# A change to a kernel

A Trainium2 kernel in raw Bass. Each change is traced through the code before it is run; then its result is given, and at the end why.

## The inputs

From the reference program:

~~~python
kernel_name = 'mk_seq_postln_d2_jaxref_r8_02b5e2'
~~~

The reference program's inputs, by name, type and shape:

~~~text
L0_attn_x: float32 [4, 256, 256]
L0_attn_wq: float32 [256, 256]
L0_attn_wk: float32 [256, 256]
L0_attn_wv: float32 [256, 256]
L0_attn_wo: float32 [256, 256]
L0_attn_fq1_w: float32 [16, 16]
L0_attn_fq1_b: float32 [16]
L0_attn_fq2_w: float32 [16, 16]
L0_attn_fq2_b: float32 [16]
L0_attn_fk1_w: float32 [16, 16]
L0_attn_fk1_b: float32 [16]
L0_attn_fk2_w: float32 [16, 16]
L0_attn_fk2_b: float32 [16]
L0_attn_norm_w: float32 [16]
L0_ffn_W_gate: float32 [16, 256]
L0_ffn_W_qkv: float32 [768, 256]
L1_attn_qkv_w: float32 [6144, 256]
L1_attn_out_w: float32 [256, 2048]
L1_attn_gate_w: float32 [2048, 256]
L1_attn_norm_w: float32 [2048]
L1_ffn_norm1_w: float32 [256]
L1_ffn_norm2_w: float32 [256]
L1_ffn_wq: float32 [256, 2048]
L1_ffn_wk: float32 [256, 512]
L1_ffn_wv: float32 [256, 512]
L1_ffn_wo: float32 [2048, 256]
L1_ffn_gate_w: float32 [256, 8]
L1_ffn_w1: float32 [8, 256, 512]
L1_ffn_w3: float32 [8, 256, 512]
L1_ffn_w2: float32 [8, 512, 256]
~~~

## The kernel

This version passes the check below. Parts that the changes do not touch are left out, as marked.

~~~python
from contextlib import ExitStack
import numpy as np
import concourse.bass as bass
from concourse import mybir
F32 = mybir.dt.float32
F32R = mybir.dt.float32r
BF16 = mybir.dt.bfloat16
ALU = mybir.AluOpType
ACT = mybir.ActivationFunctionType
X = mybir.AxisListType.X
P = 128
LEAD = 8
EPS = 1e-5
BATCH, SEQ, D = 4, 256, 256
TOK = BATCH * SEQ
NT = TOK // P
KD = D // P
TPB = SEQ // P
CAUSAL = 384
H0, HD0 = 16, 16
H1, HD1 = 32, 64
PAIRS = H1 // 2
HQ, HKV, HDQ = 16, 4, 128
GROUP = HQ // HKV
# ... lines 25 to 31 left out
class Core:
    def __init__(self, nc, dram, out, ctx):
        self.nc, self.dram, self.out, self.ctx = nc, dram, out, ctx
        self.ps = ctx.enter_context(nc.psum_tensor("ps", [P, 8, 512], F32))
# ... lines 36 to 52 left out
        self.xT = self.tile(ctx, "xT", [P, KD, TOK])
        self.xTh = self.tile(ctx, "xTh", [P, KD, TOK], F32R)
        self.xTl = self.tile(ctx, "xTl", [P, KD, TOK], F32R)
    def tile(self, ctx, name, shape, dt=F32):
        return ctx.enter_context(self.nc.sbuf_tensor(name, shape, dt))
    def sems(self, ctx, prefix, names):
        return [self.ctx.enter_context(self.nc.semaphore(f"{prefix}_{n}")) for n in names.split()]
# ... lines 60 to 64 left out
def need(eng, sem, value):
    if value > 0:
        eng.wait_ge(sem, value)
# ... lines 68 to 74 left out
def split_product(pe, out, wh, wl, xh, xl, ks):
    passes = [(wh, xl), (wl, xh), (wh, xh)]
    n = 0
    for k in ks:
        for w, x in passes:
            mm = pe.matmul(out, w(k), x(k), start=(n == 0), stop=(n == 3 * len(ks) - 1))
            n += 1
    return mm
# ... lines 83 to 85 left out
def layer0_linear_attention(c):
    nc, ps = c.nc, c.ps
# ... lines 88 to 90 left out
    with ExitStack() as ctx:
        def sb(name, shape, dt=F32):
            return c.tile(ctx, "a_" + name, shape, dt)
        w = sb("w", [P, 3, KD, D])
        wh = sb("wh", [P, 3, KD, D], F32R)
        wl = sb("wl", [P, 3, KD, D], F32R)
# ... lines 97 to 107 left out
        s_m = sb("s_m", [P, 8, CAUSAL])
# ... lines 109 to 120 left out
        zeroed, next_in, next_hi = c.sems(ctx, "a", "zeroed next_in next_hi")
# ... lines 122 to 146 left out
        def _(dve):
# ... lines 148 to 167 left out
            with dve.Fori(0, BATCH // SLOTS) as i:
# ... lines 169 to 204 left out
                def add(u):
# ... lines 206 to 381 left out
def normalise(c, tag, src, dst, rms=False, turned=None, weight=None, store=False, following=None, rms_too=None):
    nc, ps = c.nc, c.ps
    with ExitStack() as ctx:
        def sb(name, shape, dt=F32):
            return c.tile(ctx, f"{tag}_{name}", shape, dt)
# ... lines 387 to 417 left out
        def _(dve):
# ... lines 419 to 432 left out
            if rms_too is not None:
# ... lines 434 to 438 left out
                dve.tensor_scalar(rstd2[:], var[:], EPS, None, ALU.add).then_inc(var_ready, 1)
# ... lines 440 to 444 left out
                for t in range(NT):
                    dve.tensor_scalar(rms_too[:, t, :], src[:, t, :], mv[:, t, 0:1], var[:, t:t + 1], ALU.subtract, ALU.mult).then_inc(n_ready, 1)
            for t in range(NT if rms_too is None else 0):
                if rms:
                    dve.tensor_scalar(dst[:, t, :], src[:, t, :], rstd[:, t:t + 1], None, ALU.mult).then_inc(n_ready, 1)
                else:
                    dve.tensor_scalar(dst[:, t, :], src[:, t, :], mv[:, t, 0:1], rstd[:, t:t + 1], ALU.subtract, ALU.mult).then_inc(n_ready, 1)
            if turned in ("split", "both"):
                for n in range(4):
                    half, k = n // 2, n % 2
                    dve.wait_ge(hi_ready, so["hi_ready"] + n + 1)
                    cols = slice(half * 512, (half + 1) * 512)
                    if weight is None:
                        dve.tensor_tensor(c.xTl[:, k, cols], ps[:, n, :], c.xTh[:, k, cols].bitcast(F32), ALU.subtract).then_inc(lo_ready, 1)
                    else:
                        dve.scalar_tensor_tensor(c.xTl[:, k, cols], ps[:, n, :], wcol[:, k:k + 1], c.xTh[:, k, cols].bitcast(F32),
                                                 ALU.mult, ALU.subtract).then_inc(lo_ready, 1)
# ... lines 462 to 505 left out
def layer0_gated_attention(c, following):
    nc, ps = c.nc, c.ps
# ... lines 508 to 512 left out
    with ExitStack() as ctx:
        def sb(name, shape, dt=F32):
            return c.tile(ctx, "g_" + name, shape, dt)
        wh, wl = c.wh_gated, c.wl_gated
# ... lines 517 to 534 left out
        pool_sems = (padded,) = c.sems(ctx, "g", "padded")
        pe_sems = z_ps, lg_ps, kv_ps, q_ps, kT_ps, s_ps, t_ps, pv_ps, o_turned = c.sems(
            ctx, "g", "z_ps lg_ps kv_ps q_ps kT_ps s_ps t_ps pv_ps o_turned")
        dve_sems = z_ready, picked_ps, k_ready, copied, nm_ready, pT_ready, rs_ready, o_scaled, kT_copied, chain = c.sems(
            ctx, "g", "z_ready picked_ps k_ready copied nm_ready pT_ready rs_ready o_scaled kT_copied chain")
        act_sems = z_copied, e_ready, q_ready, kT_ready, p_ready, o_ready = c.sems(ctx, "g", "z_copied e_ready q_ready kT_ready p_ready o_ready")
# ... lines 541 to 556 left out
        def _(dve):
# ... lines 558 to 560 left out
            nmax, esum, emax, erec, top, first = (gstat[:, n] for n in range(6))
# ... lines 562 to 566 left out
            dve.tensor_tensor(z, logits, wide(nmax), ALU.add).then_inc(z_ready, 1)
# ... lines 568 to 573 left out
            link(dve.scalar_tensor_tensor(cand, eq, -16.0, c.iota.unsqueeze(1).broadcast_to((P, NT, H0)), ALU.mult, ALU.add))
            link(dve.tensor_reduce(first, cand, X, ALU.min))
            link(dve.tensor_tensor(one_hot, cand, wide(first), ALU.is_equal))
            link(dve.tensor_tensor(top_hot, one_hot, wide(top), ALU.mult))
            dve.wait_ge(padded, LEAD + 3)
            for t in range(NT):
                dve.wait_ge(kv_ps, LEAD + t + 1)
                kv = ps[:, 5 + t % 3, :].rearrange("p (a h d) -> p a h d", a=2, h=H0)
                dve.tensor_tensor(picked[:, 0], kv[:, 0], one_hot[:, t, :].unsqueeze(2).broadcast_to((P, H0, HD0)), ALU.mult)
                dve.tensor_tensor(picked[:, 1], kv[:, 1], top_hot[:, t, :].unsqueeze(2).broadcast_to((P, H0, HD0)), ALU.mult).then_inc(picked_ps, 1)
                dve.wait_ge(picked_ps, LEAD + t + 1)
                dve.tensor_reduce(v_pad[:, t, 0:HD0], picked[:, 1].rearrange("p h d -> p d h"), X, ALU.add)
                link(dve.tensor_reduce(k_tok[:, t, :], picked[:, 0].rearrange("p h d -> p d h"), X, ALU.add))
                for par in range(2):
                    dst = k_pad[:, t, par, :].rearrange("p (g r) -> p g r", g=4)[:, :, par * HD0:(par + 1) * HD0]
                    dve.tensor_copy(dst, k_tok[:, t, :].unsqueeze(1).broadcast_to((P, 4, HD0))).then_inc(k_ready, 1)
            dve.wait_ge(padded, LEAD + 4)
            for n in range(4):
                half, par = n // 2, n % 2
                dve.wait_ge(kT_ps, LEAD + n + 1)
                for g in range(2, 4) if half else ():
                    rows = slice(32 * g, 32 * g + 32)
                    dve.tensor_copy(k_rows[rows, 2 * g + par, half * 512:(half + 1) * 512], ps[rows, 1 + n, :]).then_inc(kT_copied, 1)
            with dve.Fori(0, BATCH // SLOTS) as i:
                dve.wait_ge(pv_ps, LEAD + QUADS * i)
                for u in range(SLOTS):
                    s = SLOTS * i + u
                    dve.tensor_scalar(q_T[:, u], q_all[:, :, bass.ds(s * SEQ, SEQ)], 1.0, None, ALU.mult)
                    dve.tensor_scalar(v_seq[:, u], v_pad[:, bass.ds(s * TPB, TPB), :], 1.0, None, ALU.mult).then_inc(copied, 1)
                for n in range(ITEMS + 9):
                    if n < ITEMS:
# ... lines 605 to 607 left out
                        dve.tensor_reduce(neg_max[:, n % 4, 1:2], ps[:, n % 3, P:CAUSAL], X, ALU.max, negate=True).then_inc(nm_ready, 1)
                    m = n - 3
                    if 0 <= m < ITEMS:
                        dve.wait_ge(t_ps, LEAD + ITEMS * i + m + 1)
                        dve.wait_ge(pv_ps, LEAD + QUADS * i + m // 4 - 1)
                        dve.tensor_copy(probsT[:, m % 8, :], ps[:, 3 + m % 2, 0:CAUSAL]).then_inc(pT_ready, 1)
                    for u in range(SLOTS):
                        for t, at in enumerate((22, 24)):
                            if n == H0 * u + at:
                                seq = TPB * (SLOTS * i + u) + t
# ... lines 618 to 621 left out
                                dve.tensor_tensor(o_tok[:, t], turned[:, :, 0:HD0], rsum[:, t, :].unsqueeze(2).broadcast_to((P, H0, HD0)), ALU.mult).then_inc(o_scaled, 1)
                                dve.wait_ge(o_scaled, LEAD + seq + 1)
                                tile = bass.ds(seq, 1)
                                dve.tensor_tensor(c.y[:, tile, :], o_tok[:, t].rearrange("p h d -> p (h d)").unsqueeze(1), c.x[:, tile, :], ALU.add)
        @block.scalar
        def _(act):
# ... lines 628 to 637 left out
            for n in range(4):
                half, par = n // 2, n % 2
                act.wait_ge(kT_ps, LEAD + n + 1)
                for g in range(2 if half else 4):
                    rows = slice(32 * g, 32 * g + 32)
                    act.activation(k_rows[rows, 2 * g + par, half * 512:(half + 1) * 512], ps[rows, 1 + n, :], ACT.Copy).then_inc(kT_ready, 1)
            with act.Fori(0, BATCH // SLOTS) as i:
                act.activation(table[:], c.iota[:, 0:1], ACT.Exp)
                for n in range(ITEMS + 5):
                    if n < ITEMS:
                        act.wait_ge(nm_ready, LEAD + ITEMS * i + n + 1)
                        act.wait_ge(t_ps, LEAD + ITEMS * i + n - 3)
                        for b, cols in enumerate((slice(0, P), slice(P, CAUSAL))):
                            ex = act.activation(probs[:, n % 4, cols], ps[:, n % 3, cols], ACT.Exp, bias=neg_max[:, n % 4, b:b + 1])
                        ex.then_inc(p_ready, 1)
                    for u in range(SLOTS):
                        for half, at in enumerate((12, 20)):
                            if n == H0 * u + at:
                                act.wait_ge(pv_ps, LEAD + QUADS * i + 4 * u + 2 * half + 2)
                                act.wait_ge(o_turned, LEAD + TPB * (SLOTS * i + u))
                                act.activation(o_sb[:, half, :], ps[:, 6 + half, :], ACT.Copy).then_inc(o_ready, 1)
        @block.tensor
        def _(pe):
            give_lead(pe, pe_sems)
            for n in range(2):
                half = slice(n * 512, (n + 1) * 512)
                split_product(pe, ps[0:H0, 5 + n, :], lambda k: wh[:, k, QKV:], lambda k: wl[:, k, QKV:],
                              lambda k: c.xTh[:, k, half], lambda k: c.xTl[:, k, half], range(KD)).then_inc(z_ps, 1)
            for n in range(4):
# ... lines 667 to 671 left out
                m, half = n // 2, slice(n % 2 * 512, (n % 2 + 1) * 512)
                split_product(pe, ps[:, 1 + n, :], lambda k: wh[:, k, m * P:(m + 1) * P], lambda k: wl[:, k, m * P:(m + 1) * P],
                              lambda k: c.xTh[:, k, half], lambda k: c.xTl[:, k, half], range(KD)).then_inc(q_ps, 1)
            for t in range(NT):
                tok = slice(t * P, (t + 1) * P)
                if t >= 3:
                    pe.wait_ge(picked_ps, LEAD + t - 2)
                split_product(pe, ps[:, 5 + t % 3, :], lambda k: c.xTh[:, k, tok], lambda k: c.xTl[:, k, tok],
                              lambda k: wh[:, k, D:QKV], lambda k: wl[:, k, D:QKV], range(KD)).then_inc(kv_ps, 1)
# ... lines 681 to 694 left out
            with pe.Fori(0, BATCH // SLOTS) as i:
                def scores(n):
# ... lines 697 to 702 left out
                    pe.matmul(bank[:, 0:CAUSAL], c.ident16[:], c.neg16[:], start=True, stop=False)
                    pe.matmul(bank[:, 0:P], q_T[:, u, m, 0:P], rows[:, bass.ds((SLOTS * i + u) * SEQ, P)], start=False, stop=False)
                    pe.matmul(bank[:, P:CAUSAL], q_T[:, u, m, P:SEQ], rows[:, bass.ds((SLOTS * i + u) * SEQ, SEQ)], start=False, stop=True).then_inc(s_ps, 1)
# ... lines 706 to 711 left out
                def values(quad):
# ... lines 713 to 719 left out
                    for q in range(4):
                        mm = pe.matmul(out[PAD * q:PAD * (q + 1), P:SEQ], v_seq[:, u, 1, :], probsT[:, (4 * quad + q) % 8, SEQ:CAUSAL],
                                       start=False, stop=True)
                    mm.then_inc(pv_ps, 1)
                def turn_outputs(u, t):
                    pe.wait_ge(o_ready, LEAD + 2 * (SLOTS * i + u) + 2)
                    pe.wait_ge(o_scaled, LEAD + TPB * (SLOTS * i + u) + t)
# ... lines 727 to 738 left out
                        if n - H0 * u in (21, 23):
                            turn_outputs(u, (n - H0 * u - 21) // 2)
class DecayWeights:
    PROJ = KD * 4 * P
    def __init__(self, c, ctx):
        def sb(name, shape, dt=F32):
            return c.tile(ctx, "d_" + name, shape, dt)
        self.c = c
# ... lines 747 to 770 stand in the diff
        qk = self.projections(self.stage[:, 0:self.PROJ], slice(0, 2 * P))
        wh, wl = self.wh[:, :, 0:2 * P], self.wl[:, :, 0:2 * P]
        pool.wait_ge(self.qk_in, 16 * (n + 1))
# ... lines 774 to 788 stand in the diff
        pool.tensor_tensor(self.wo[:], wo, norm_w, ALU.mult).then_inc(self.o_scaled, 1)
        pool.wait_ge(self.o_scaled, n + 1)
        pool.tensor_tensor(self.wo_hi[:], self.wo[:], self.nought[:].broadcast_to((P, D)), ALU.add).then_inc(self.o_high, 1)
        pool.wait_ge(self.o_high, n + 1)
# ... lines 793 to 805 stand in the diff
    HALF = TOK // 2
    STEPS = 2 * PAIRS
# ... lines 808 to 820 stand in the diff
        sq_sum = sb("sq_sum", [P, TOK])
        gated = sb("gated", [P, HALF])
        gated_hi = sb("gated_hi", [P, HALF], F32R)
        gated_lo = sb("gated_lo", [P, HALF], F32R)
        ones = sb("ones", [P, 1])
        stat = sb("stat", [P, 3, NT])
        first_keys = k_T[:].rearrange("p (b n) -> p b n", b=2)[:, :, 0:P]
        (decay_in,) = c.sems(ctx, "d", "decay_in")
        qk_ps, v_ps, g_ps, s_ps, pv_ps, op_ps, ss_ps = c.sems(ctx, "d", "qk_ps v_ps g_ps s_ps pv_ps op_ps ss_ps")
        sm_ready, og_ready, out_lo, qk_lo, var_ready, rs_ready = c.sems(ctx, "d", "sm_ready og_ready out_lo qk_lo var_ready rs_ready")
        qk_out, v_out, g_out, out_hi, qk_hi, sq_ready, acc_out, sd_ready = c.sems(ctx, "d", "qk_out v_out g_out out_hi qk_hi sq_ready acc_out sd_ready")
        sq_added, zeros = c.sems(ctx, "d", "sq_added zeros")
        block = ctx.enter_context(nc.Block())
        GATE_OF, VALUES_OF = 7, 6
        @block.sync
# ... lines 836 to 843 stand in the diff
                    sp.dma_start(decay[:], c.dram["decay"][(s + 1) % PAIRS]).then_inc(decay_in, 16)
# ... lines 845 to 854 stand in the diff
            pool.memset(sq_sum[:], 0.0).then_inc(zeros, 1)
            pool.wait_ge(zeros, 2)
            pool.wait_ge(qk_ps, 2)
            pre.split_qk(pool, 1)
# ... lines 859 to 871 stand in the diff
        @block.vector
        def _(dve):
            def low_queries(s):
                dve.wait_ge(qk_hi, 2 * s + 1)
                dve.tensor_tensor(q_lo, q_T[:], q_hi.bitcast(F32), ALU.subtract).then_inc(qk_lo, 1)
            def low_keys(s):
                dve.wait_ge(qk_hi, 2 * s + 2)
                dve.tensor_tensor(k_lo, first_keys, k_hi.bitcast(F32), ALU.subtract).then_inc(qk_lo, 1)
            def mask(s, b):
                dve.wait_ge(s_ps, 2 * s + b + 1)
                if b == 0:
                    dve.wait_ge(decay_in, 16 * (s + 1))
                    need(dve, pv_ps, s)
                dve.tensor_tensor(s_m[:, 2 * b:2 * b + 2, :], ps[:, 2 + 2 * b:4 + 2 * b, 0:CAUSAL], decay[:], ALU.mult).then_inc(sm_ready, 1)
            def gate_out(s):
                dve.wait_ge(pv_ps, s + 1)
                dve.wait_ge(g_out, s + 1)
                need(dve, out_hi, s)
                dve.scalar_tensor_tensor(gated[:], gate[:], 1.0, ps[:, VALUES_OF, :], ALU.add, ALU.mult).then_inc(og_ready, 1)
            def low_out(s):
                dve.wait_ge(out_hi, s + 1)
                need(dve, op_ps, s)
                dve.tensor_tensor(gated_lo[:], gated[:], gated_hi[:].bitcast(F32), ALU.subtract).then_inc(out_lo, 1)
            def variance(half):
                cols = slice(4 * half, 4 * half + 4)
                dve.wait_ge(ss_ps, half + 1)
                dve.tensor_scalar(stat[:, 0, cols], ps[:, 3, 0:4], 1.0 / (H1 * HD1), EPS, ALU.mult, ALU.add).then_inc(var_ready, 1)
            def scale(half):
                cols = slice(4 * half, 4 * half + 4)
                dve.wait_ge(sd_ready, half + 1)
                dve.reciprocal(stat[:, 2, cols], stat[:, 1, cols]).then_inc(rs_ready, 1)
                dve.wait_ge(rs_ready, 2 * half + 1)
                dve.tensor_scalar(stat[:, 0, cols], stat[:, 2, cols], 0.5, None, ALU.mult).then_inc(rs_ready, 1)
                dve.wait_ge(rs_ready, 2 * half + 2)
            following.split(dve)
            low_queries(0)
            low_keys(0)
            for s in range(STEPS):
                mask(s, 0)
                mask(s, 1)
                gate_out(s)
                if s == PAIRS + 1:
                    variance(0)
                low_out(s)
                if s + 1 < STEPS:
                    low_queries(s + 1)
                    low_keys(s + 1)
                if s == PAIRS + 1:
                    scale(0)
                    dve.wait_ge(acc_out, 2)
                    for t in range(4):
                        dve.scalar_tensor_tensor(c.y[:, t, :], c.y[:, t, :], stat[:, 0, t:t + 1], c.x[:, t, :], ALU.mult, ALU.add)
            variance(1)
            scale(1)
            dve.wait_ge(op_ps, STEPS)
            for t in range(4, NT):
                dve.scalar_tensor_tensor(c.y[:, t, :], ps[:, t // 2 % 2, t % 2 * D:(t % 2 + 1) * D], stat[:, 0, t:t + 1], c.x[:, t, :], ALU.mult, ALU.add)
        @block.scalar
        def _(act):
            def queries(s):
                act.wait_ge(qk_ps, 2 * s + 1)
                act.activation(q_T[:], ps[:, 2, :], ACT.Silu).then_inc(qk_out, 1)
                act.wait_ge(qk_out, 2 * s + 1)
                act.activation(q_hi, q_T[:], ACT.Copy).then_inc(qk_hi, 1)
            def keys(s):
                act.wait_ge(qk_ps, 2 * s + 2)
                act.activation(k_T[:], ps[:, 4, :], ACT.Silu).then_inc(qk_out, 1)
                act.wait_ge(qk_out, 2 * s + 2)
                act.activation(k_hi, first_keys, ACT.Copy).then_inc(qk_hi, 1)
            def root(half):
# ... lines 942 to 956 stand in the diff
                need(act, op_ps, s)
                act.activation(gated_hi[:], gated[:], ACT.Copy).then_inc(out_hi, 1)
# ... lines 959 to 964 stand in the diff
                    root(0)
            root(1)
        @block.tensor
        def _(pe):
            def tokens(s):
                half = s // PAIRS
                return slice(half * HALF, (half + 1) * HALF)
            def clear():
                for bank in range(2):
                    pe.matmul(ps[:, bank, :], c.warm16[:, 0:P], c.warm16[:], start=True, stop=False, skip_group_check=True)
            def project_in(s, cols, bank):
                return split_product(pe, ps[:, bank, :], lambda k: wh[:, k, cols], lambda k: wl[:, k, cols],
                                     lambda k: c.xTh[:, k, tokens(s)], lambda k: c.xTl[:, k, tokens(s)], range(KD))
            def queries_keys(s):
# ... lines 979 to 1000 stand in the diff
                    for n, (k, q) in enumerate(((k_hi, q_lo), (k_lo, q_hi), (k_hi, q_hi))):
                        for bank, rows in heads:
                            pe.matmul(bank[:, 0:SEQ], k[rows, b, :], q[rows, queries], start=(n == 0), stop=(n == 2))
                    for bank, rows in heads:
# ... lines 1005 to 1018 stand in the diff
                for o, ws, ready in ((gated_hi, (pre.wo_lo, pre.wo_hi), out_hi), (gated_lo, (pre.wo_hi,), out_lo)):
                    pe.wait_ge(ready, s + 1)
                    for t in range(4):
                        for w in ws:
                            mm = pe.matmul(ps[:, t // 2, t % 2 * D:(t % 2 + 1) * D], o[:, t * P:(t + 1) * P], w[:], start=False, stop=False, skip_group_check=True)
                mm.then_inc(op_ps, 1)
            def squares(half):
                pe.wait_ge(sq_added, PAIRS * (half + 1))
                pe.wait_ge(zeros, 2)
                for t in range(4):
                    mm = pe.matmul(ps[:, 3, t:t + 1], sq_sum[:, (4 * half + t) * P:(4 * half + t + 1) * P], ones[:], start=True, stop=True)
# ... lines 1030 to 1044 stand in the diff
                project_out(s)
            squares(1)
class GroupedWeights:
    def __init__(self, c, ctx):
        def sb(name, shape, dt=F32):
            return c.tile(ctx, "e_" + name, shape, dt)
        self.stage = sb("stage", [P, 1 + GROUP, KD, P])
        self.wh = sb("wh", [P, 1 + GROUP, KD, P], F32R)
        self.wl = sb("wl", [P, 1 + GROUP, KD, P], F32R)
        self.wv = sb("wv", [P, KD, HKV * P])
        self.wvh = sb("wvh", [P, KD, HKV * P], F32R)
        self.wvl = sb("wvl", [P, KD, HKV * P], F32R)
        self.rope = sb("rope", [P, 4, 512])
        self.loaded, self.tables_in, self.hi = c.sems(ctx, "e", "loaded tables_in hi")
        self.c = c
    def load(self, sp):
        dram = self.c.dram
        for tile, source in ((self.stage, dram["w_grouped"][0]), (self.wv, dram["wv_grouped"])):
            sp.dma_start(tile[:], source).then_inc(self.loaded, 16)
        sp.dma_start(self.rope[:], dram["rope"]).then_inc(self.tables_in, 16)
    def prepare(self, pool):
        pass
    def split(self, eng):
        eng.wait_ge(self.loaded, 32)
        eng.tensor_copy(self.wh[:], self.stage[:]).then_inc(self.hi, 1)
        eng.tensor_copy(self.wvh[:], self.wv[:]).then_inc(self.hi, 1)
        eng.wait_ge(self.hi, 2)
        eng.tensor_tensor(self.wl[:], self.stage[:], self.wh[:].bitcast(F32), ALU.subtract)
        eng.tensor_tensor(self.wvl[:], self.wv[:], self.wvh[:].bitcast(F32), ALU.subtract)
def layer1_grouped_attention(c, pre, spent):
    nc, ps = c.nc, c.ps
    PIECES = 1 + GROUP
    with ExitStack() as ctx:
        def sb(name, shape, dt=F32):
            return c.tile(ctx, "e_" + name, shape, dt)
        stage, wh, wl, rope = pre.stage, pre.wh, pre.wl, pre.rope
# ... lines 1081 to 1084 left out
        k_T = spent.stage[:, 0:TOK]
# ... lines 1086 to 1092 left out
        probs = sb("probs", [P, 4, CAUSAL])
        probsT = sb("probsT", [P, 2, CAUSAL])
# ... lines 1095 to 1097 left out
        stage_in, wo_in = c.sems(ctx, "e", "stage_in wo_in")
        pe_sems = proj_ps, v_ps, s_ps, t_ps, pv_ps, wo_ps = c.sems(ctx, "e", "proj_ps v_ps s_ps t_ps pv_ps wo_ps")
        dve_sems = w_hi, w_split, turned_ps, nm_ready, rs_ready, v_copied, pT_ready, wo_high, wo_split, o_low = c.sems(
            ctx, "e", "w_hi w_split turned_ps nm_ready rs_ready v_copied pT_ready wo_high wo_split o_low")
        act_sems = v_ready, p_ready, o_high = c.sems(ctx, "e", "v_ready p_ready o_high")
        pool_sems = roped, pn_ready = c.sems(ctx, "e", "roped pn_ready")
# ... lines 1104 to 1113 left out
        first = [("k", 1), ("k", 0), ("q", 2 * GROUP), ("q", 2 * GROUP + 1)]
# ... lines 1115 to 1118 left out
        def projected(g, key):
            return LEAD + len(first) + len(order) * g + order.index(key) + 1
# ... lines 1121 to 1127 left out
        def half_of(key):
            return slice(key[1] % 2 * 512, (key[1] % 2 + 1) * 512)
        @block.sync
        def _(sp):
            sp.dma_start(wo[:], c.dram["wo_grouped"][0]).then_inc(wo_in, 16)
            with sp.Fori(0, HKV) as g:
                sp.wait_ge(w_split, LEAD + PIECES * g)
                sp.dma_start(stage[:].rearrange("p a k n -> p (a k) n"),
                             c.dram["w_grouped"][bass.ds(g + 1, 1)].rearrange("b p a k n -> p (b a k) n")).then_inc(stage_in, 16)
                sp.wait_ge(wo_split, LEAD + GROUP * (g + 1))
                sp.dma_start(wo[:], c.dram["wo_grouped"][bass.ds(g + 1, 1)].rearrange("b p h d -> p (b h) d")).then_inc(wo_in, 16)
        @block.gpsimd
        def _(pool):
            give_lead(pool, pool_sems)
            def rotate(key, count, slot):
                pool.wait_ge(turned_ps, count)
                dst = k_T[:, half_of(key)] if key[0] == "k" else q_T[:, key[1] // 2 % 2, half_of(key)]
                pool.tensor_tensor(dst, by_cos[:, slot, :], by_sin[:, slot, :], ALU.add).then_inc(roped, 1)
            for n, key in enumerate(first):
                rotate(key, LEAD + n + 1, n % 2)
            with pool.Fori(0, HKV) as g:
                for t in range(ITEMS + 2):
                    if 1 <= t <= ITEMS:
                        u = t - 1
                        pool.wait_ge(rs_ready, LEAD + ITEMS * g + u + 1)
                        pool.tensor_tensor(probs[:, u % 4, 0:P], probs[:, u % 4, 0:P], rsum[:, u % 4, 0:1].broadcast_to((P, P)), ALU.mult).then_inc(pn_ready, 1)
                        pool.tensor_tensor(probs[:, u % 4, P:CAUSAL], probs[:, u % 4, P:CAUSAL], rsum[:, u % 4, 1:2].broadcast_to((P, SEQ)), ALU.mult).then_inc(pn_ready, 1)
# ... lines 1155 to 1160 left out
        def _(dve):
# ... lines 1162 to 1169 left out
            dve.wait_ge(pre.tables_in, 16)
            def split_out(head, n):
                dve.tensor_copy(wo_hi[:, head], wo[:, head]).then_inc(wo_high, 1)
                dve.wait_ge(wo_high, LEAD + n)
                dve.tensor_tensor(wo_lo[:, head], wo[:, head], wo_hi[:, head].bitcast(F32), ALU.subtract).then_inc(wo_split, 1)
            for n, key in enumerate(first):
# ... lines 1176 to 1180 left out
            with dve.Fori(0, HKV) as g:
                for t in range(ITEMS + 3):
                    if t < ITEMS:
# ... lines 1184 to 1187 left out
                        dve.tensor_reduce(neg_max[:, t % 4, 1:2], bank[:, P:CAUSAL], X, ALU.max, negate=True).then_inc(nm_ready, 1)
# ... lines 1189 to 1199 left out
                    if 2 <= t < ITEMS + 2 and t not in project_at:
# ... lines 1201 to 1203 left out
                        dve.tensor_copy(probsT[:, u % 2, :], ps[:, 6, 0:CAUSAL]).then_inc(pT_ready, 1)
                    if t >= 3:
                        u = t - 3
                        dve.wait_ge(o_high, LEAD + ITEMS * g + u + 1)
                        dve.wait_ge(wo_ps, LEAD + ITEMS * g + u - 1)
                        dve.tensor_tensor(o_lo[:, u % 2, :], ps[:, 7, 0:SEQ], o_hi[:, u % 2, :].bitcast(F32), ALU.subtract).then_inc(o_low, 1)
# ... lines 1210 to 1215 left out
                    if t in split_at:
                        piece = split_at[t]
                        dve.wait_ge(stage_in, 16 * g + 16)
                        dve.tensor_copy(wh[:, piece], stage[:, piece]).then_inc(w_hi, 1)
                        dve.wait_ge(w_hi, LEAD + PIECES * g + piece + 1)
                        dve.tensor_tensor(wl[:, piece], stage[:, piece], wh[:, piece].bitcast(F32), ALU.subtract).then_inc(w_split, 1)
# ... lines 1222 to 1226 left out
        def _(act):
            give_lead(act, act_sems)
            for t in range(NT):
                act.wait_ge(v_ps, LEAD + t + 1)
                act.activation(v_all[:, t, :], ps[:, 6 + t % 2, :], ACT.Copy).then_inc(v_ready, 1)
            with act.Fori(0, HKV) as g:
                act.activation(table[:], c.iota[:, 0:1], ACT.Exp)
                for t in range(ITEMS + 3):
# ... lines 1235 to 1241 left out
                    if t >= 2 and t in project_at:
# ... lines 1243 to 1245 left out
                        act.activation(probsT[:, u % 2, :], ps[:, 6, 0:CAUSAL], ACT.Copy).then_inc(pT_ready, 1)
                    if t >= 3:
# ... lines 1248 to 1250 left out
                        act.activation(o_hi[:, u % 2, :], ps[:, 7, 0:SEQ], ACT.Copy).then_inc(o_high, 1)
        @block.tensor
        def _(pe):
            give_lead(pe, pe_sems)
            def project(key):
                piece = 0 if key[0] == "k" else 1 + key[1] // 2 % GROUP
                half = half_of(key)
                split_product(pe, ps[:, 4 + at[key] % 2, :], lambda k: wh[:, piece, k, :], lambda k: wl[:, piece, k, :],
                              lambda k: c.xTh[:, k, half], lambda k: c.xTl[:, k, half], range(KD)).then_inc(proj_ps, 1)
            def project_v(t):
# ... lines 1261 to 1263 left out
                split_product(pe, ps[:, 6 + t % 2, :], lambda k: c.xTh[:, k, tok], lambda k: c.xTl[:, k, tok],
                              lambda k: pre.wvh[:, k, :], lambda k: pre.wvl[:, k, :], range(KD)).then_inc(v_ps, 1)
# ... lines 1266 to 1280 left out
            with pe.Fori(0, HKV) as g:
                for t in range(ITEMS + 4):
                    if t < ITEMS:
                        b = t % 4
                        if b == 0:
                            pe.wait_ge(roped, LEAD + len(first) + len(order) * g + 2 * (t // 4))
# ... lines 1287 to 1291 left out
                        pe.matmul(bank[:, P:CAUSAL], q[:, P:SEQ], keys, start=False, stop=True).then_inc(s_ps, 1)
# ... lines 1293 to 1315 left out
                    if 3 <= t < ITEMS + 3:
# ... lines 1317 to 1323 left out
                        pe.matmul(out[:, P:SEQ], v[:, TPB * b + 1, :], s[:, SEQ:CAUSAL], start=False, stop=True).then_inc(pv_ps, 1)
# ... lines 1325 to 1327 left out
class RoutedExperts:
    W1, W3, W2, WC = 0, KD * FF, 2 * KD * FF, 3 * KD * FF
    def __init__(self, c, ctx):
        def sb(name, shape, dt=F32):
            return c.tile(ctx, "f_" + name, shape, dt)
# ... lines 1333 to 1341 left out
        self.loaded, self.norm_in, self.rows_zeroed, self.hi, self.made = c.sems(ctx, "f", "loaded norm_in rows_zeroed hi made")
    def load(self, sp):
        sp.dma_start(self.wg[:], self.c.dram["w_router"]).then_inc(self.loaded, 16)
        sp.dma_start(self.wcol[:], self.c.dram["norm2"]).then_inc(self.norm_in, 16)
        zeros = self.c.warm16[:].bitcast(F32).unsqueeze(1).broadcast_to((P, SLOTS // P, D))
        sp.dma_start(self.rows.rearrange("(n p) d -> p n d", p=P), zeros).then_inc(self.rows_zeroed, 16)
    def prepare(self, pool):
# ... lines 1349 to 1351 left out
        pool.tensor_tensor(self.wgl[:], self.wg[:], self.wgh[:].bitcast(F32), ALU.subtract).then_inc(self.made, 1)
        pool.memset(self.ones16[:], 1.0).then_inc(self.made, 1)
        pool.tensor_tensor(self.before16[:], self.c.tri[:, 0:P], self.c.ident, ALU.subtract).then_inc(self.made, 1)
def layer1_experts(c, pre):
    nc, ps = c.nc, c.ps
    W1, W3, W2, WC = pre.W1, pre.W3, pre.W2, pre.WC
    FT = FF // P
    PARTS = (slice(W1, W3), slice(W3, W2), slice(W2, WC))
    GATHERS = 4
    with ExitStack() as ctx:
        def sb(name, shape, dt=F32):
            return c.tile(ctx, "f_" + name, shape, dt)
# ... lines 1364 to 1369 left out
        earlier = sb("earlier", [P, EXPERTS + 1, EXPERTS])
# ... lines 1371 to 1381 left out
        stage = [sb(f"stage{n}", [P, WC]) for n in range(2)]
        wh = [sb(f"wh{n}", [P, WC], F32R) for n in range(2)]
        wl = [sb(f"wl{n}", [P, WC], F32R) for n in range(2)]
# ... lines 1385 to 1445 left out
        def _(dve):
# ... lines 1447 to 1449 left out
            m1, m2, first, diff, ex, den, p1, p2 = (gs[:, n] for n in range(8))
# ... lines 1451 to 1492 left out
            def weight_low(j, part):
                dve.wait_ge(w_high, 3 * j + part + 1)
                cols = PARTS[part]
# ... lines 1496 to 1712 left out
def kernel(**inputs):
# ... lines 1714 to 1736 left out
    wq, wk, wv = (a[f"L1_ffn_{n}"] for n in ("wq", "wk", "wv"))
# ... lines 1738 to 1754 left out
    dram = {}
    for name in arrays:
        arrays[name] = np.ascontiguousarray(arrays[name])
        dram[name] = nc.dram_tensor("in_" + name, arrays[name].shape, mybir.dt.from_np(arrays[name].dtype), kind="ExternalInput").ap()
# ... lines 1759 to 1762 left out
~~~

## The check

Each version is built for the chip and then run in the instruction-level simulator with its race detector on. The run must end, and the outputs must be finite and agree with the reference within bounds. A version can fail by a data race, a semaphore race, a deadlock, NaN or inf, wrong values, a read of memory that it has not written, or a refusal by the build. The simulator fills memory that was never written with NaN and refuses most reads of bytes that still belong to an earlier tile. The race detector takes semaphore waits and drains, with what follows from them, as order. Queue order serves between TensorE's matmuls and transposes, except in the row-tile case below; on another engine it does not order a compute instruction's write after an earlier compute instruction's read, whatever the distance. It also counts as data races, when nothing orders them, two engines on one PSUM bank and 32-partition quadrant, reads included; two matmuls from different row tiles of one tiling mode into one bank and quadrant; and two Pool instructions in which different Q7 cores both read or both write the same 16 partitions, the cores being counted from each operand's start partition. A wait on an engine's compute instruction covers its earlier compute instructions. Most reads of SBUF or PSUM bytes last written under another tensor's name are refused, padding included.

## Change 1, to the kernel above

~~~diff
--- before.py
+++ after.py
@@ -747,24 +747,30 @@
         self.stage = sb("stage", [P, self.PROJ + D + 1])
         self.wh = sb("wh", [P, KD, 3 * P], F32R)
         self.wl = sb("wl", [P, KD, 3 * P], F32R)
-        self.wv = sb("wv", [P, KD, P])
+        self.stage_v = sb("stage_v", [P, KD, 2, P])
+        self.wvh = sb("wvh", [P, KD, 2, P], F32R)
+        self.wvl = sb("wvl", [P, KD, 2, P], F32R)
         self.wo = sb("wo", [P, D])
         self.wo_hi = sb("wo_hi", [P, D], F32R)
         self.wo_lo = sb("wo_lo", [P, D], F32R)
         self.nought = sb("nought", [P, 1])
-        self.qk_in, self.gv_in, self.o_in, self.zeroed = c.sems(ctx, "d", "qk_in gv_in o_in zeroed")
-        self.qk_high, self.qk_split, self.g_high, self.gv_split, self.o_scaled, self.o_high, self.o_split = c.sems(
-            ctx, "d", "qk_high qk_split g_high gv_split o_scaled o_high o_split")
+        self.qk_in, self.g_in, self.v_in, self.o_in, self.zeroed = c.sems(ctx, "d", "qk_in g_in v_in o_in zeroed")
+        self.qk_high, self.qk_split, self.g_high, self.g_split, self.v_high, self.v_split, self.o_scaled, self.o_high, self.o_split = c.sems(
+            ctx, "d", "qk_high qk_split g_high g_split v_high v_split o_scaled o_high o_split")
     def projections(self, tile, cols):
         return tile.rearrange("p (k n) -> p k n", k=KD)[:, :, cols]
     def load_qk(self, sp, n):
         cols = slice(0, 2 * P)
         source = self.projections(self.c.dram["w_decay"][n % PAIRS][:, 0:self.PROJ], cols)
         sp.dma_start(self.projections(self.stage[:, 0:self.PROJ], cols), source).then_inc(self.qk_in, 16)
-    def load_gv(self, sp, n):
-        cols = slice(2 * P, 4 * P)
+    def load_g(self, sp, n):
+        cols = slice(2 * P, 3 * P)
         source = self.projections(self.c.dram["w_decay"][n % PAIRS][:, 0:self.PROJ], cols)
-        sp.dma_start(self.projections(self.stage[:, 0:self.PROJ], cols), source).then_inc(self.gv_in, 16)
+        sp.dma_start(self.projections(self.stage[:, 0:self.PROJ], cols), source).then_inc(self.g_in, 16)
+    def load_v(self, sp, n):
+        for j in range(2):
+            source = self.projections(self.c.dram["w_decay"][(2 * n + j) % PAIRS][:, 0:self.PROJ], slice(3 * P, 4 * P))
+            sp.dma_start(self.stage_v[:, :, j, :], source).then_inc(self.v_in, 16)
     def load_o(self, sp, n):
         sp.dma_start(self.stage[:, self.PROJ:], self.c.dram["w_decay"][n % PAIRS][:, self.PROJ:]).then_inc(self.o_in, 16)
     def split_qk(self, pool, n):
@@ -774,15 +780,19 @@
         pool.tensor_tensor(wh, qk, self.nought[:].unsqueeze(1).broadcast_to((P, KD, 2 * P)), ALU.add).then_inc(self.qk_high, 1)
         pool.wait_ge(self.qk_high, n + 1)
         pool.tensor_tensor(wl, qk, wh.bitcast(F32), ALU.subtract).then_inc(self.qk_split, 1)
-    def split_gv(self, pool, n):
-        gv = self.projections(self.stage[:, 0:self.PROJ], slice(2 * P, 4 * P))
-        nought = self.nought[:].unsqueeze(1).broadcast_to((P, KD, P))
+    def split_g(self, pool, n):
+        g = self.projections(self.stage[:, 0:self.PROJ], slice(2 * P, 3 * P))
         wh, wl = self.wh[:, :, 2 * P:], self.wl[:, :, 2 * P:]
-        pool.wait_ge(self.gv_in, 16 * (n + 1))
-        pool.tensor_tensor(wh, gv[:, :, 0:P], nought, ALU.add).then_inc(self.g_high, 1)
-        pool.tensor_tensor(self.wv[:], gv[:, :, P:], nought, ALU.add)
+        pool.wait_ge(self.g_in, 16 * (n + 1))
+        pool.tensor_tensor(wh, g, self.nought[:].unsqueeze(1).broadcast_to((P, KD, P)), ALU.add).then_inc(self.g_high, 1)
         pool.wait_ge(self.g_high, n + 1)
-        pool.tensor_tensor(wl, gv[:, :, 0:P], wh.bitcast(F32), ALU.subtract).then_inc(self.gv_split, 1)
+        pool.tensor_tensor(wl, g, wh.bitcast(F32), ALU.subtract).then_inc(self.g_split, 1)
+    def split_v(self, pool, n):
+        stage, wh, wl = (t[:].rearrange("p k j n -> p (k j n)") for t in (self.stage_v, self.wvh, self.wvl))
+        pool.wait_ge(self.v_in, 32 * (n + 1))
+        pool.tensor_tensor(wh, stage, self.nought[:].broadcast_to((P, KD * 2 * P)), ALU.add).then_inc(self.v_high, 1)
+        pool.wait_ge(self.v_high, n + 1)
+        pool.tensor_tensor(wl, stage, wh.bitcast(F32), ALU.subtract).then_inc(self.v_split, 1)
     def split_o(self, pool, n):
         wo, norm_w = self.stage[:, self.PROJ:self.PROJ + D], self.stage[:, self.PROJ + D:].broadcast_to((P, D))
         pool.wait_ge(self.o_in, 16 * (n + 1))
@@ -793,13 +803,15 @@
         pool.tensor_tensor(self.wo_lo[:], self.wo[:], self.wo_hi[:].bitcast(F32), ALU.subtract).then_inc(self.o_split, 1)
     def load(self, sp):
         self.load_qk(sp, 0)
-        self.load_gv(sp, 0)
+        self.load_v(sp, 0)
+        self.load_g(sp, 0)
         self.load_o(sp, 0)
     def prepare(self, pool):
         pool.memset(self.nought[:], 0.0).then_inc(self.zeroed, 1)
         pool.wait_ge(self.zeroed, 1)
         self.split_qk(pool, 0)
-        self.split_gv(pool, 0)
+        self.split_v(pool, 0)
+        self.split_g(pool, 0)
         self.split_o(pool, 0)
 def layer1_decay_attention(c, pre, following):
     nc, ps = c.nc, c.ps
@@ -808,13 +820,13 @@
     with ExitStack() as ctx:
         def sb(name, shape, dt=F32):
             return c.tile(ctx, "d_" + name, shape, dt)
-        wh, wl, wv = pre.wh, pre.wl, pre.wv
+        wh, wl, wvh, wvl = pre.wh, pre.wl, pre.wvh, pre.wvl
         q_hi, q_lo = (w[:].rearrange("p k n -> p (k n)")[:, 0:HALF] for w in (c.wh_gated, c.wl_gated))
         k_hi, k_lo = (w[:].rearrange("p k n -> p (k n)")[:, HALF:HALF + 2 * P].rearrange("p (b n) -> p b n", b=2) for w in (c.wh_gated, c.wl_gated))
         decay = sb("decay", [P, 2, CAUSAL])
         q_T = sb("q_T", [P, HALF])
         k_T = sb("k_T", [P, HALF])
-        v = sb("v", [P, 4, P])
+        v = sb("v", [P, 4, 2, P])
         gate = sb("gate", [P, HALF])
         s_m = sb("s_m", [P, 4, CAUSAL])
         sq = sb("sq", [P, HALF])
@@ -836,8 +848,9 @@
         def _(sp):
             sp.dma_start(decay[:], c.dram["decay"][0]).then_inc(decay_in, 16)
             pre.load_qk(sp, 1)
-            pre.load_gv(sp, 1)
+            pre.load_g(sp, 1)
             pre.load_o(sp, 1)
+            pre.load_v(sp, 1)
             for s in range(STEPS):
                 if s + 1 < STEPS:
                     sp.wait_ge(sm_ready, 2 * s + 2)
@@ -845,10 +858,13 @@
                 if s + 2 < STEPS:
                     sp.wait_ge(pre.qk_split, s + 2)
                     pre.load_qk(sp, s + 2)
-                    sp.wait_ge(pre.gv_split, s + 2)
-                    pre.load_gv(sp, s + 2)
+                    sp.wait_ge(pre.g_split, s + 2)
+                    pre.load_g(sp, s + 2)
                     sp.wait_ge(pre.o_split, s + 2)
                     pre.load_o(sp, s + 2)
+                if s % 2 == 1 and s + 3 < STEPS:
+                    sp.wait_ge(pre.v_split, s // 2 + 2)
+                    pre.load_v(sp, s // 2 + 2)
         @block.gpsimd
         def _(pool):
             pool.memset(ones[:], 1.0).then_inc(zeros, 1)
@@ -859,13 +875,16 @@
             for s in range(STEPS):
                 if s + 1 < STEPS:
                     pool.wait_ge(g_ps, s + 1)
-                    pre.split_gv(pool, s + 1)
+                    pre.split_g(pool, s + 1)
                 if s + 2 < STEPS:
                     pool.wait_ge(qk_ps, 2 * s + 4)
                     pre.split_qk(pool, s + 2)
                 if s + 1 < STEPS:
                     pool.wait_ge(op_ps, s + 1)
                     pre.split_o(pool, s + 1)
+                if s % 2 == 0 and s + 2 < STEPS:
+                    pool.wait_ge(v_ps, s + 2)
+                    pre.split_v(pool, s // 2 + 1)
                 cols = slice(s // PAIRS * HALF, (s // PAIRS + 1) * HALF)
                 pool.wait_ge(sq_ready, s + 1)
                 pool.tensor_tensor(sq_sum[:, cols], sq_sum[:, cols], sq[:], ALU.add).then_inc(sq_added, 1)
@@ -942,15 +961,18 @@
                 cols = slice(4 * half, 4 * half + 4)
                 act.wait_ge(var_ready, half + 1)
                 act.activation(stat[:, 1, cols], stat[:, 0, cols], ACT.Sqrt).then_inc(sd_ready, 1)
+            def values_of(n):
+                for b in range(2):
+                    act.wait_ge(v_ps, 2 * n + b + 1)
+                    act.activation(v[:, 2 * b:2 * b + 2].rearrange("p t j d -> p (t j d)"), ps[:, 3 + 2 * b, :], ACT.Silu).then_inc(v_out, 1)
             queries(0)
             keys(0)
+            values_of(0)
             for s in range(STEPS):
                 if s == PAIRS:
                     act.wait_ge(op_ps, PAIRS)
                     for bank in range(2):
                         act.activation(c.y[:, 2 * bank:2 * bank + 2, :].rearrange("p t d -> p (t d)"), ps[:, bank, :], ACT.Copy).then_inc(acc_out, 1)
-                act.wait_ge(v_ps, s + 1)
-                act.activation(v[:].rearrange("p t d -> p (t d)"), ps[:, VALUES_OF, :], ACT.Silu).then_inc(v_out, 1)
                 act.wait_ge(g_ps, s + 1)
                 act.activation(gate[:], ps[:, GATE_OF, :], ACT.Tanh, scale=0.5).then_inc(g_out, 1)
                 act.wait_ge(og_ready, s + 1)
@@ -959,6 +981,8 @@
                 if s + 1 < STEPS:
                     queries(s + 1)
                     keys(s + 1)
+                    if s % 2 == 1:
+                        values_of(s // 2 + 1)
                 need(act, sq_added, s)
                 act.activation(sq[:], ps[:, VALUES_OF, :], ACT.Square).then_inc(sq_ready, 1)
                 if s == PAIRS + 1:
@@ -979,22 +1003,24 @@
                 pe.wait_ge(pre.qk_split, s + 1)
                 project_in(s, slice(0, P), 2).then_inc(qk_ps, 1)
                 project_in(s, slice(P, 2 * P), 4).then_inc(qk_ps, 1)
-            def values_in(s):
-                pe.wait_ge(pre.gv_split, s + 1)
-                need(pe, sq_ready, s)
-                first = tokens(s).start
-                for t in range(4):
-                    for k in range(KD):
-                        mm = pe.matmul(ps[:, VALUES_OF, t * P:(t + 1) * P], c.xT[:, k, first + t * P:first + (t + 1) * P], wv[:, k, :],
-                                       start=(k == 0), stop=(k == KD - 1))
-                mm.then_inc(v_ps, 1)
+            def values_in(n):
+                pe.wait_ge(pre.v_split, n + 1)
+                first = tokens(2 * n).start
+                for b in range(2):
+                    for t in (2 * b, 2 * b + 1):
+                        cols = slice(first + t * P, first + (t + 1) * P)
+                        mm = split_product(pe, ps[:, 3 + 2 * b, t % 2 * D:(t % 2 + 1) * D], lambda k: c.xTh[:, k, cols], lambda k: c.xTl[:, k, cols],
+                                           lambda k: wvh[:, k].rearrange("p j n -> p (j n)"), lambda k: wvl[:, k].rearrange("p j n -> p (j n)"), range(KD))
+                    mm.then_inc(v_ps, 1)
             def gates_in(s):
+                pe.wait_ge(pre.g_split, s + 1)
                 need(pe, g_out, s)
                 project_in(s, slice(2 * P, 3 * P), GATE_OF).then_inc(g_ps, 1)
             def scores(s):
                 if s == PAIRS + 2:
                     pe.wait_ge(var_ready, 1)
                 pe.wait_ge(qk_lo, 2 * s + 2)
+                pe.wait_ge(v_out, 2 * (s // 2) + 2)
                 for b in range(2):
                     heads = [(ps[:, 2 + 2 * b + h, :], slice(h * HD1, (h + 1) * HD1)) for h in range(2)]
                     queries, late = slice(b * SEQ, (b + 1) * SEQ), slice(b * SEQ + P, (b + 1) * SEQ)
@@ -1005,14 +1031,14 @@
                         mm = pe.matmul(bank[:, SEQ:CAUSAL], k_T[rows, late], q_T[rows, late], start=True, stop=True)
                     mm.then_inc(s_ps, 1)
             def values(s):
-                pe.wait_ge(v_out, s + 1)
+                need(pe, sq_ready, s)
                 for b in range(2):
                     pe.wait_ge(sm_ready, 2 * s + b + 1)
                     outs = [ps[r:r + HD1, VALUES_OF, b * SEQ:(b + 1) * SEQ] for r in (0, HD1)]
                     for n, out in enumerate(outs):
-                        pe.matmul(out, v[:, TPB * b, n * HD1:(n + 1) * HD1], s_m[:, 2 * b + n, 0:SEQ], start=True, stop=False)
+                        pe.matmul(out, v[:, TPB * b, s % 2, n * HD1:(n + 1) * HD1], s_m[:, 2 * b + n, 0:SEQ], start=True, stop=False)
                     for n, out in enumerate(outs):
-                        mm = pe.matmul(out[:, P:SEQ], v[:, TPB * b + 1, n * HD1:(n + 1) * HD1], s_m[:, 2 * b + n, SEQ:CAUSAL], start=False, stop=True)
+                        mm = pe.matmul(out[:, P:SEQ], v[:, TPB * b + 1, s % 2, n * HD1:(n + 1) * HD1], s_m[:, 2 * b + n, SEQ:CAUSAL], start=False, stop=True)
                 mm.then_inc(pv_ps, 1)
             def project_out(s):
                 pe.wait_ge(pre.o_split, s + 1)
@@ -1030,15 +1056,17 @@
                 mm.then_inc(ss_ps, 1)
             clear()
             queries_keys(0)
+            values_in(0)
             for s in range(STEPS):
                 scores(s)
-                values_in(s)
                 gates_in(s)
                 values(s)
                 if s == PAIRS + 1:
                     squares(0)
                 if s + 1 < STEPS:
                     queries_keys(s + 1)
+                    if s % 2 == 1:
+                        values_in(s // 2 + 1)
                 if s == PAIRS:
                     pe.wait_ge(acc_out, 2)
                     clear()
~~~

### Trace

1. Hunks in order.
 - DecayWeights.__init__: `wv` goes; `stage_v`, `wvh`, `wvl` [P, 2, 2, 128] arrive; the semaphores split into g_* and v_*.
 - Loads and splits: `load_gv` becomes `load_g` and `load_v` (two pairs per load, 32 counts); `split_gv` becomes `split_g` and `split_v`.
 - `load`/`prepare`: order qk, v, g, o.
 - layer1: `v` becomes [P, 4, 2, P].
 - sync: `load_v(1)` up front, then on odd s `load_v(s // 2 + 2)`.
 - Pool: `split_v(s // 2 + 1)` on even s after `v_ps` s + 2.
 - ACT: `values_of(n)` reads banks 3 and 5, increments `v_out` twice; the old per-step read of bank 6 goes.
 - PE: `values_in(n)` writes banks 3 and 5 for two pairs; `gates_in` waits `g_split`; `scores` waits `v_out`; `values` waits `sq_ready`.
 - PE loop: `values_in(0)` before it, `values_in(s // 2 + 1)` after `queries_keys(s + 1)` on odd s.

2. Constants: H1 = 32, so PAIRS = 16 and STEPS = 32. HALF = 512, KD = 2, D = 256. Each new tile is 2*2*128*4 = 2048 bytes per partition; `wv` gave back 1024 and `v` grew by 2048. Net growth is 7168 bytes. The total cannot be formed from the printed lines.

3. Operands of `split_v`: the tiles are flattened to [P, 512], `nought` [P,1] is broadcast to 512. All are SBUF, so Pool may touch them. `wvh` is written and then read under its own name after `v_high` n + 1. `wvl` is complete at `v_split` n + 1, which PE waits for. The matmul pair is F32R on both sides (xTh/xTl with wvh/wvl), with 256 output columns. This closes.

4. Do the DMA counts of `v_in` mix? `load_v(0)` gives 32 and `split_v(0)` waits 32 in `prepare`. `load_v(1)` is issued in the later block. `load_v(2)` at s = 1 waits `v_split` 2, which is `split_v(1)` having consumed 64. In the middle, s = 15 waits 9 and loads 9. The last load is s = 27: load 15, wait 15. At s = 29, s + 3 = 32 fails the test. Pool's last split is s = 28: `split_v(15)` waits 512 = 32 * 16. No wait meets increments of a later load.

5. Does anything deadlock? Pool s = 0 waits `v_ps` 2, given by `values_in(0)` before the loop. PE at s = 1 needs `v_split` 2 for `values_in(1)`; Pool reaches `split_v(1)` in s = 0 after `op_ps` 1, which PE gives in `project_out(0)`. ACT at s = 1 does queries(2), keys(2), then `values_of(1)` waiting `v_ps` 3 and 4, issued by PE before `project_out(1)`. `scores(2)` waits `v_out` 4, which follows. Last: s = 29 runs `values_in(15)` with `v_split` 16 from Pool s = 28. At s = 31 `scores` waits `v_out` 32, supplied by n = 15. No cycle.

6. Bank 6: `values(s)` overwrites what DVE `gate_out(s - 1)` and ACT Square read. `need(pe, sq_ready, s)` covers ACT. ACT's Square at s - 1 follows its wait on `og_ready` s, so DVE's read is covered too. Bank 7: `need(pe, g_out, s)` is kept. This closes.

7. `v` write after read: `values_of(1)` overwrites what `values(0)` and `values(1)` read. It waits `v_ps` 3, from a matmul issued after `values(1)`. The Trainium skill's TensorE page says matmuls start and complete in program order, so that increment covers the reads. `wvh` rewritten by `split_v(1)` waits `v_ps` 2, likewise.

8. Banks 3 and 5 against the mask: `scores(s)` fills banks 2 to 5 and DVE `mask` reads them. `values(s)` waits `sm_ready` 2s + 2 before `values_in` writes 3 and 5. In the other direction, `scores(s + 1)` waits `v_out`, so ACT has left banks 3 and 5. The two `start` groups in one bank run one after the other on disjoint columns, so clearing the bits in the second loses nothing. This closes for an ordinary step.

9. Bank 3 has one more user: `squares(half)` writes `ps[:, 3, t:t + 1]`, and DVE `variance` reads `ps[:, 3, 0:4]` after `ss_ps`. Is the read over before `values_in` reuses bank 3? `squares(0)` runs at s == PAIRS + 1 = 17. 17 is odd and 18 < 32, so in the same trip PE goes on to `queries_keys(18)` and `values_in(9)`, whose first group is bank 3 columns 0:256 (b = 0, t = 0), covering columns 0:4.
 The guard is `if s == PAIRS + 2: pe.wait_ge(var_ready, 1)` in `scores(18)`, which comes after `values_in(9)` in PE order.

10. Can another wait between the two cover it? `queries_keys(18)` waits `qk_split` 19, from `split_qk(pool, 18)` in Pool's trip s = 16, after `qk_ps` 36, i.e. `queries_keys(17)`. `values_in(9)` waits `v_split` 10, from `split_v(9)` in Pool's trip 16, after `op_ps` 17 and `v_ps` 18. Both can be met before `squares(0)` is even issued, so neither descends from `variance(0)`. `variance(0)` is DVE work after `gate_out(17)`, itself behind `pv_ps` 18 and `g_out` 18. PE's `project_out(17)`, which waits `out_lo` 18 and would have followed variance on DVE, also comes after `values_in(9)`.
 So the DVE read of bank 3 and the PE write to bank 3 have no order. Before the change the first write to bank 3 after `squares(0)` was in `scores(18)`, behind the guard.

11. Other end: `squares(1)` follows the loop, and no `values_in` comes after it, so `variance(1)` is safe. The final read by `variance(1)` has no rival.

12. Weighing. Steps 3 to 8 close. Step 10 leaves an unordered pair on one bank, same bytes, on every schedule: DVE `ps[:, 3, 0:4]` against the matmuls of `values_in(9)`. The Trainium skill's PSUM page says a TensorE write and a VectorE read of one bank and quadrant collide rather than being arbitrated. Wrong statistics could follow if the write won, but the detector reports the missing order first. The forecast is a data race at s = 17; a space refusal is the small remaining alternative, since the SBUF total is unseen.

Verdict before the run: it fails with a data race (chance of passing: 3 in 100).

### Result

The version failed with a data race.

~~~text
PsumBankConflict: PSUM bank conflict (core 0): PE WRITE(ps) and the earlier DVE READ(ps) both use PSUM bank 3, partitions 0-31, and nothing orders them: the earlier instruction is DVE instruction #579 and engine PE is only synchronized with DVE instructions through #577.
Prior Instruction I-4345 : DVE TensorScalarPtr wait:S[d_ss_ps]>=1 out=[dt.float32@d_stat_set:[[24, 128], [1, 4]]] in=[dt.float32@ps_set+1536:[[4096, 128], [1, 4]], 0.00048828125, 0.00001] op0=AluOpType.mult reverse0=False op1=AluOpType.add reverse1=False apply_transpose=False is_tensor_scalar_addr=False is_scalar_tensor_tensor=False is_tensor_tensor_scan=False negate_second_output=False  update:S[d_var_ready]++1
Current Instruction I-6565 :  PE Matmult wait:S[d_v_split]>=10 out=[dt.float32@ps_set+1536:[[4096, 128], [1, 256]]] in=[dt.float32r@d_wvl_set:[[512, 128], [1, 256]], dt.float32r@xTh_set+512:[[2048, 128], [1, 128]]] start_tensor_calc=True stop_tensor_calc=False tile_size=(128, 128) tile_position=(0, 0) 
~~~

## Trying a fix

Steps 9 and 10 found this fault: DVE #579 is `variance(0)`, which increments `var_ready`, and PE I-6565, waiting `v_split` 10, opens `values_in(9)` in bank 3. PE knows DVE only through #577. The existing `var_ready` guard must also precede these matmuls; `values_in` is where the new write begins.

~~~diff
--- before.py
+++ after.py
@@ -1006,4 +1006,6 @@
             def values_in(n):
                 pe.wait_ge(pre.v_split, n + 1)
+                if 2 * n == PAIRS + 2:
+                    pe.wait_ge(var_ready, 1)
                 first = tokens(2 * n).start
                 for b in range(2):
~~~

With PAIRS = 16 the condition holds only at n = 9, so the first write to bank 3 after `squares(0)` now follows the increment of `variance(0)`. That DVE instruction needs `ss_ps` 1 and the work of `gate_out(17)`, all issued before `values_in(9)`, so no cycle forms. No tile or count changes. `squares(1)` has no later rival. The remaining risk is a fault later in the run that the first one hid. Chance of passing: 92 in 100.

The patched version passed the check.

The run confirms that the wait in `values_in` orders the bank 3 read before the new write; the patched version was not run on a chip. It cures the fault with no more order than needed, since `values_in(9)` starts in bank 3. What is given up is the overlap of `variance(0)` with that projection and with the matmuls that PE issues after it. The wait in `scores` is now redundant but harmless, and no other place needs mending.

## Why change 1 failed

The check counts two engines on one PSUM bank and quadrant, with nothing to order them, as a data race. The PSUM page of the Trainium skill states that a TensorE write and a VectorE read there at the same time raise an error, and that the read mostly gets wrong data. A chip has no other order here, so it can be harmed (not run).

The trace in hindsight. The forecast was right, and steps 9 and 10 decided it. The 256 columns of the message's write confirm step 9's count.

Step 10's "Both can be met before `squares(0)` is even issued" holds: the latest PE increment that either needs is `op_ps` 17, from `project_out(16)`. Step 2 left the space total open on unprinted lines; the build got as far as a simulated run, which settles that doubt, and the patched version adds no tile.

To carry over. When a change gives a PSUM writer other banks or another place in its engine's order, list every other user of those banks, including one-off ones in a special trip, and check, for each user on another engine, that waits order its reads and writes against the new write.
